# A change to a kernel

A Trainium2 kernel in raw Bass. Each change is traced through the code before it is run; then its result is given, and at the end why.

## The inputs

From the reference program:

~~~python
kernel_name = 'mk_sandwich_d1_jaxref_r8_1482c4'
_drawn_inputs = setup_inputs
def setup_inputs(seed: int=0):
    np.random.seed(seed)
    _w = jnp.asarray
    def _L0_attn_setup():
        import jax, jax.numpy as jnp
        import numpy as np
        B, N, E = (2, 256, 256)
        H, D = (16, 128)
        BASE = 10000.0
        def rope(t, offset=0):
            d = t.shape[-1]
            pos = jnp.arange(t.shape[1], dtype=jnp.float32) + offset
            inv = BASE ** (-jnp.arange(0, d, 2, dtype=jnp.float32) / d)
            ang = pos[:, None] * inv[None, :]
            cos = jnp.cos(ang)[None, :, None, :]
            sin = jnp.sin(ang)[None, :, None, :]
            t1, t2 = (t[..., :d // 2], t[..., d // 2:])
            return jnp.concatenate([t1 * cos - t2 * sin, t2 * cos + t1 * sin], axis=-1)
        key = jax.random.key(seed)
        ks = jax.random.split(key, 6)
        s = lambda k, shape, fan: jax.random.normal(k, shape, jnp.float32) / np.sqrt(fan)
        return {'x': jax.random.normal(ks[0], (B, N, E), jnp.float32), 'Wq': s(ks[1], (H * D, E), E), 'Wkv': s(ks[2], (2 * D, E), E), 'Wkvh': s(ks[3], (2 * H, E), E), 'Wg': s(ks[4], (2 * H, E), E), 'Wout': s(ks[5], (E, H * D), H * D)}
    _L0_attn_in = _L0_attn_setup()
    def _L0_ffn_setup():
        import jax, jax.numpy as jnp
        import numpy as np
        GROUP_SIZE = 64
        def ternary_quant(w_fp32, g=GROUP_SIZE):
            w = w_fp32.astype(jnp.bfloat16)
            w_g = w.reshape(-1, g)
            scale = jnp.clip(jnp.mean(jnp.abs(w_g), axis=-1, keepdims=True), 1e-08, None)
            q = jnp.clip(jnp.round(w_g / scale), -1, 1)
            w_hat = (q * scale).reshape(w.shape)
            return w + jax.lax.stop_gradient(w_hat - w)
        def rms_norm(x):
            eps = jnp.finfo(x.dtype).eps.astype(jnp.float32)
            xf = x.astype(jnp.float32)
            inv = jax.lax.rsqrt(jnp.mean(xf * xf, axis=-1, keepdims=True) + eps)
            return (xf * inv).astype(x.dtype)
        key = jax.random.key(seed)
        k1, k2, k3 = jax.random.split(key, 3)
        B, S, D = (2, 256, 256)
        H = 4 * D
        x = jax.random.normal(k1, (B, S, D), dtype=jnp.float32).astype(jnp.bfloat16)
        w_gate_up = jax.random.normal(k2, (2 * H, D), dtype=jnp.float32) * 0.02
        w_proj = jax.random.normal(k3, (D, H), dtype=jnp.float32) * 0.02
        return {'x': x, 'w_gate_up': w_gate_up, 'w_proj': w_proj}
    _L0_ffn_in = _L0_ffn_setup()
    _d = {'L0_attn_x': _L0_attn_in['x'], 'L0_attn_Wq': _L0_attn_in['Wq'], 'L0_attn_Wkv': _L0_attn_in['Wkv'], 'L0_attn_Wkvh': _L0_attn_in['Wkvh'], 'L0_attn_Wg': _L0_attn_in['Wg'], 'L0_attn_Wout': _L0_attn_in['Wout'], 'L0_ffn_w_gate_up': _L0_ffn_in['w_gate_up'], 'L0_ffn_w_proj': _L0_ffn_in['w_proj']}
    _x0 = _d['L0_attn_x']
    _d['L0_attn_x'] = jax.random.normal(jax.random.fold_in(jax.random.key(seed), 1), (16, 256, 256), dtype=_x0.dtype)
    del _x0
    return _d
def setup_inputs(seed=0):
    import zlib
    import numpy as np
    out = dict(_drawn_inputs(seed))
    spreads = {}
    factors = {}
    for name, (base, spread) in spreads.items():
        noise = np.random.default_rng([zlib.crc32(name.encode()), seed]).standard_normal(out[name].shape)
        drawn = base * np.exp(spread * noise) if base else spread * noise
        out[name] = jnp.asarray(drawn.astype(out[name].dtype))
    for name, factor in factors.items():
        out[name] = (out[name] * factor).astype(out[name].dtype)
    return out
~~~

## The kernel

This version passes the check below. Parts that the changes do not touch are left out, as marked.

~~~python
from contextlib import ExitStack
import numpy as np
import concourse.bass as bass
from concourse import mybir
F32 = mybir.dt.float32
F32R = mybir.dt.float32r
BF16 = mybir.dt.bfloat16
ACT = mybir.ActivationFunctionType
ALU = mybir.AluOpType
AX = mybir.AxisListType
P = 128
BATCH, N, E = 16, 256, 256
H, D = 16, 128
FF = 4 * E
GROUP = 64
# ... lines 16 to 18 left out
NT = N // P
ET = E // P
TILES = BATCH * NT
HP = 2
PAIRS = H // HP
STEPS = BATCH * PAIRS
FT = FF // P
MASKED = -1e30
# ... lines 27 to 34 stand in the diff
FLEAD = 6
FSTART = PAIRS + 3
# ... lines 37 to 39 left out
def sandwich_kernel(nc, x, wq, wkv, wkvh, wg, wout, wgu, wproj, rope, out):
    ctx = ExitStack()
    with ctx:
        def sb(name, shape, dt=F32):
            return ctx.enter_context(nc.sbuf_tensor(name, shape, dt))
# ... lines 45 to 66 stand in the diff
        vals_lo = [sb(f"vals_lo{i}", [P, NT, D], F32R) for i in range(2)]
        vh_col = [sb(f"vh_col{i}", [P, NT, 2 * H]) for i in range(2)]
        o_hi_all = sb("o_hi", [P, 2, HP, N], F32R)
# ... lines 70 to 76 stand in the diff
        used = [0]
        def carve(*shape):
            n = int(np.prod(shape))
            a = arena[:, used[0]:used[0] + n]
            used[0] += n
            assert used[0] <= ARENA
            if len(shape) == 2:
                a = a.rearrange("p (a b) -> p a b", b=shape[1])
            return a
# ... lines 86 to 103 stand in the diff
        kvw = carve(N)
        kv_cum = [carve(N) for _ in range(2)]
        small = carve(128)
# ... lines 107 to 134 stand in the diff
        hid = [carve(FT, N) for _ in range(2)]
        x2n = [carve(NT, E) for _ in range(2)]
        assert used[0] <= y_at
        used[0] = T_at
# ... lines 139 to 141 left out
        assert used[0] <= front_at_word
        used[0] = front_at_word
        squares = [carve(FT, N)]
# ... lines 145 to 151 stand in the diff
        rsum = [small[:, 16 + 4 * i:20 + 4 * i] for i in range(4)]
        rinv = [small[:, 96 + 8 * i:104 + 8 * i] for i in range(4)]
# ... lines 154 to 166 left out
        kh_dram = nc.dram_tensor("kh_rows", [BATCH, H, N], F32, kind="Internal").ap()
        psum = ctx.enter_context(nc.psum_tensor("psum", [P, 8, 512], F32))
        bank = [psum[:, i, :] for i in range(8)]
        Q_BANK, O_BANK, Y_BANK, F_BANK = bank[0], bank[5], bank[6], bank[7]
        S_BANK, PT_BANK = bank[1:3], bank[3:5]
        heads = lambda ap, n: ap.rearrange("p (h n) -> p h n", n=n)
        consts = sem("consts")
# ... lines 174 to 186 stand in the diff
            sem(k) for k in ("v_ready", "v_hi_done", "v_lo_done", "vh_turned", "vh_copied"))
        kh_stored = sem("kh_stored")
# ... lines 189 to 196 stand in the diff
            sem(k) for k in ("s_ready", "s_max", "p_exp", "p_inv", "p_ready"))
        pt_ready, pt_hi_done, pt_lo_done, o_ready, o_hi_done, o_lo_done, y_added = (
            sem(k) for k in ("pt_ready", "pt_hi_done", "pt_lo_done", "o_ready", "o_hi_done", "o_lo_done", "y_added"))
        wt_in = [sem(f"wt_in{i}") for i in range(2)]
        wt_cast, wt_summed, wt_scaled, wt_compared, wt_decided, wt_signed, wt_changed, wt_done, wt_turned, wt_copied = (
            sem(f"wt_{k}") for k in ("cast", "summed", "scaled", "compared", "decided", "signed", "changed", "done",
                                     "turned", "copied"))
        x2_stats, x2_aggr, x2_eps, x2_inv, x2_norm, x2_turned, x2_hi_done, x2_lo_done = (
            sem(f"x2_{k}") for k in ("stats", "aggr", "eps", "inv", "norm", "turned", "hi_done", "lo_done"))
# ... lines 206 to 209 left out
        z_scaled, z_stats, z_aggr, z_eps, z_inv, z_norm, res_done = (
            sem(k) for k in ("z_scaled", "z_stats", "z_aggr", "z_eps", "z_inv", "z_norm", "res_done"))
        stored = [sem(f"stored{i}") for i in range(2)]
        block = ctx.enter_context(nc.Block())
        def at_least(eng, s, value):
            if not (isinstance(value, int) and value <= 0):
                eng.wait_ge(s, value)
        def pair_at(g0, s, lag):
            g = g0 + (s - lag)
            if isinstance(g0, int) and not 0 <= g < STEPS:
                return None
            return g, (s - lag) % PAIRS, s < lag
        def front_at(g0, s, stage):
            if s == FRONT[stage] and not (isinstance(g0, int) and g0 + PAIRS >= STEPS):
                return g0 + PAIRS
# ... lines 225 to 257 left out
        def x_tiles(g0):
            return x_batch(g0, NT * E // PAIRS)
# ... lines 260 to 277 stand in the diff
                i = LATER + s * LATER_A_STEP
                return range(i, min(i + LATER_A_STEP, len(turns)))
            return ()
        @block.sync
        def _(sp):
# ... lines 283 to 291 stand in the diff
            sp.dma_start(X[:, NT:2 * NT, :], tile_rows[:, NT:2 * NT, :]).then_inc(x_second, 16)
            sp.dma_start(stage_q1, q_rows[:, QF:H, :]).then_inc(w_in["q1"], 16)
            sp.dma_start(stage_o, wout.rearrange("(t p) c -> p t c", p=P)).then_inc(w_in["o"], 16)
            sp.dma_start(X[:, 2 * NT:half, :], tile_rows[:, 2 * NT:half, :]).then_inc(x_half, 16)
            kh_flat = kh_dram.rearrange("b h n -> (b h n)")
            gu_rows = wgu.rearrange("(c t p) e -> c p t e", p=P, t=FF // E)
            pr_rows = wproj.rearrange("(c p) f -> c p f", p=P)
            def address(value):
                return value if isinstance(value, int) else sp.snap(value)
            def store_kh(c0, par):
                row = kh_flat[bass.ds(address(c0 * (H * N // PAIRS)), H * N)]
                sp.wait_ge(cum_done, c0 + PAIRS)
                sp.dma_start(row.rearrange("(h n) -> h n", n=N), kv_cum[par][0:H, :]).then_inc(kh_stored, 16)
            def spread_kh(g0, par, s):
# ... lines 306 to 317 stand in the diff
                    if c is not None:
                        at_least(sp, wt_cast, c - 1)
                        if c < CHUNKS - ET:
                            sp.dma_start(w_stage[c % 2].rearrange("p (t e) -> p t e", e=E), gu_rows[c])\
                              .then_inc(wt_in[c % 2], 16)
                        else:
                            sp.dma_start(w_stage[c % 2], pr_rows[c - (CHUNKS - ET)]).then_inc(wt_in[c % 2], 16)
# ... lines 325 to 342 left out
        def _(pool):
# ... lines 344 to 356 left out
            def invert_x(c0):
                pool.wait_ge(ln1_aggr, c0 + PAIRS)
                at_least(pool, ln1_done, c0)
                nc.gpsimd.tensor_tensor(ln1_rstd, ln1_agg[:, :, 1], eps[:, 0:1].to_broadcast([P, NT]), ALU.add)\
                    .then_inc(ln1_eps, PAIRS)
# ... lines 362 to 373 stand in the diff
                    .then_inc(ln2_eps, PAIRS)
                pool.wait_ge(ln2_eps, c0 + PAIRS)
                nc.gpsimd.tensor_tensor(ln2_rstd, ln2_rstd, minus_half[:, 0:NT], ALU.pow).then_inc(ln2_inv, PAIRS)
            def residual(c0):
# ... lines 378 to 390 stand in the diff
                    g, p, _ = at
# ... lines 392 to 407 stand in the diff
                if at:
                    g, p, _ = at
# ... lines 410 to 412 left out
                    nc.gpsimd.tensor_tensor(tb, tb, r.unsqueeze(3).to_broadcast([P, HP, 3, P]), ALU.mult).then_inc(p_ready, 1)
            def weights_scale(g0, s):
                c = chunk_at(g0, s, "scale")
                if c is not None:
                    q, spread = w_signs[c % 2], w_scale[c % 2].unsqueeze(2).to_broadcast([P, FF // GROUP, GROUP])
# ... lines 418 to 424 left out
            def step(u0, s):
# ... lines 426 to 467 left out
                if at:
                    u, i = at
                    pool.wait_ge(z_norm, u * NT + NT)
                    at_least(pool, stored[i], (u - i) * 8)
# ... lines 472 to 478 stand in the diff
                    c0 = tail_at(g0, s, "invert")
                    if c0 is not None:
# ... lines 481 to 498 left out
        def _(pe):
            def three_passes(o, pairs_hi_lo, start=True, stop=True, skip=False):
                passes = [ab for ah, al, bh, bl in pairs_hi_lo for ab in ((ah, bh), (ah, bl), (al, bh))]
                for i, (a, b) in enumerate(passes):
                    last = nc.tensor.matmul(o, a, b, start=start and i == 0, stop=stop and i == len(passes) - 1,
                                            skip_group_check=skip)
                return last
            def turn_weight(i):
                what, _, _, b, left = turns[i]
# ... lines 508 to 524 stand in the diff
                              for j in range(2) for t in range(ET)]
                for o, i_ in blocks:
                    n = i_.shape[0]
                    last = nc.tensor.transpose(o, i_, ident[0:n, 0:n])
                last.then_inc(w_turned, 1)
            def turn_x(c0, par):
                pe.wait_ge(ln1_done, c0 + PAIRS)
                at_least(pe, vh_copied, c0)
                for k in range(ET):
                    for t in range(NT):
                        last = nc.tensor.transpose(F_BANK[:, k * N + t * P:k * N + (t + 1) * P],
                                                   xn[:, t, k * P:(k + 1) * P], ident[:, :])
                last.then_inc(xt_turned, PAIRS)
# ... lines 538 to 552 stand in the diff
                pe.wait_ge(v_lo_done, c0 + PAIRS)
                for t in range(NT):
                    last = nc.tensor.matmul(F_BANK[:, t * 2 * H:(t + 1) * 2 * H], kv_cum[par][0:2 * H, t * P:(t + 1) * P],
                                            ident[0:2 * H, 0:2 * H], start=True, stop=True)
                last.then_inc(vh_turned, PAIRS)
            def project(g0, par, s):
                at = pair_at(g0, s, LAG["project"])
                if at:
                    g, p, _ = at
                    if p == 0:
# ... lines 563 to 573 stand in the diff
                at = pair_at(g0, s, LAG["score"])
                if at:
                    g, p, _ = at
# ... lines 577 to 591 stand in the diff
                    g, p, _ = at
                    tb = T[p % 2]
                    if isinstance(g0, int) and g == 0:
                        pe.wait_ge(w_lo_done, len(turns) - 2)
# ... lines 596 to 713 left out
            def batch(g0, par, steps):
                for s in range(steps):
# ... lines 716 to 723 left out
                    c0 = front_at(g0, s, "turn")
                    if c0 is not None:
                        turn_x(c0, 1 - par)
# ... lines 727 to 737 stand in the diff
                    if c0 is not None:
                        turn_vh(c0, 1 - par)
# ... lines 740 to 743 left out
            turn_x(0, 0)
# ... lines 745 to 750 stand in the diff
        def _(act):
            def weight_hi(i):
                what, hi, _, b, _ = turns[i]
                o, view = turn_target(what, hi)
                act.wait_ge(w_turned, i + 1)
                nc.scalar.activation(o, view(bank[b]), ACT.Copy).then_inc(w_hi_done, 1)
            def split_x(c0, par):
                act.wait_ge(xt_turned, c0 + PAIRS)
# ... lines 759 to 769 stand in the diff
            def values_hi(c0, par):
                act.wait_ge(v_ready, c0 + PAIRS)
                at_least(act, o_ready, c0 - PAIRS)
                nc.scalar.activation(vals_hi[par][:, :, :].rearrange("p t d -> p (t d)"), F_BANK[:, 0:N], ACT.Copy)\
                    .then_inc(v_hi_done, PAIRS)
            def copy_y(c0):
# ... lines 776 to 791 stand in the diff
                    g, p, _ = at
# ... lines 793 to 901 left out
            def batch(g0, par, steps):
                for s in range(steps):
# ... lines 904 to 908 left out
                    split_o(g0, s)
# ... lines 910 to 941 stand in the diff
                o, view = turn_target(what, lo)
# ... lines 943 to 945 left out
            def stats_x(c0):
                xs = x_tiles(c0)
                for t in range(NT):
                    nc.vector.bn_stats(ln1_stat[:, t, :], xs[:, t, :]).then_inc(ln1_stats, PAIRS // NT)
# ... lines 950 to 953 left out
            def norm_x(c0, par):
                xs = x_tiles(c0)
                dve.wait_ge(ln1_inv, c0 + PAIRS)
                at_least(dve, xt_turned, c0)
                for t in range(NT):
                    nc.vector.tensor_scalar(xn[:, t, :], xs[:, t, :], ln1_agg[:, t, 0:1], ln1_rstd[:, t:t + 1],
                                            ALU.subtract, ALU.mult).then_inc(ln1_done, PAIRS // NT)
            def split_x(c0, par):
                dve.wait_ge(xt_hi_done, c0 + PAIRS)
                nc.vector.tensor_tensor(xt_lo[par][:, :, :].rearrange("p k n -> p (k n)"), F_BANK,
# ... lines 964 to 973 stand in the diff
                nc.vector.memset(decay[rows, 0:1], 1.0).then_inc(decay_done, PAIRS // 2)
                nc.vector.reciprocal(decay[rows, 1:N], gate_e[rows, 0:N - 1]).then_inc(decay_done, PAIRS // 2)
# ... lines 976 to 990 left out
            def values_lo(c0, par):
                dve.wait_ge(v_hi_done, c0 + PAIRS)
                nc.vector.tensor_tensor(vals_lo[par][:, :, :].rearrange("p t d -> p (t d)"), F_BANK[:, 0:N],
                                        vals_hi[par][:, :, :].rearrange("p t d -> p (t d)").bitcast(F32), ALU.subtract)\
                    .then_inc(v_lo_done, PAIRS)
# ... lines 996 to 1008 left out
            def norm_y(c0):
                dve.wait_ge(ln2_inv, c0 + PAIRS)
                dve.wait_ge(x1_done, c0 + PAIRS)
# ... lines 1012 to 1025 stand in the diff
                    g, p, _ = at
                    dve.wait_ge(s_ready, head_count(g, j))
# ... lines 1028 to 1030 left out
            def invert_sums(g0, s):
                at = pair_at(g0, s, LAG["softmax"])
                if at:
                    g, p, _ = at
# ... lines 1035 to 1107 left out
            def step(u0, s):
# ... lines 1109 to 1183 left out
                if at:
# ... lines 1185 to 1187 left out
                    for t in range(NT):
                        nc.vector.tensor_scalar(zn[i][:, t, :], z[i][:, t, :], z_agg[:, t, 0:1], z_rstd[:, t:t + 1],
                                                ALU.subtract, ALU.mult).then_inc(z_norm, 1)
            def batch(g0, par, steps):
# ... lines 1192 to 1198 stand in the diff
                        gather_x(c0)
# ... lines 1200 to 1209 stand in the diff
                        weigh_kv(c0)
# ... lines 1211 to 1225 left out
                    split_o(g0, s)
# ... lines 1227 to 1240 stand in the diff
                    weights_sum(g0, s)
# ... lines 1242 to 1253 left out
            split_x(0, 0)
# ... lines 1255 to 1261 stand in the diff
            sum_kv(0, 0)
            over_batches(dve, batch)
            over_units(dve, step)
def rope_tables():
    d = np.arange(0, D, 2, dtype=np.float32)
# ... lines 1267 to 1274 stand in the diff
    import concourse.bacc as bacc
# ... lines 1276 to 1283 left out
~~~

## The check

Each version is built for the chip and then run in the instruction-level simulator with its race detector on. The run must end, and the outputs must be finite and agree with the reference within bounds. A version can fail by a data race, a semaphore race, a deadlock, NaN or inf, wrong values, a read of memory that it has not written, or a refusal by the build. The simulator fills memory that was never written with NaN and refuses most reads of bytes that still belong to an earlier tile.

## Change 1, to the kernel above

~~~diff
--- before.py
+++ after.py
@@ -27,8 +27,8 @@
 ARENA = 15872
 LAG = dict(project=0, swap=0, key=0, rope=1, score=1, softmax=2, turn=3, value=4, out=5)
 DRAIN = LAG["out"] + 3
-FRONT = dict(stats=0, norm=1, turn=2, split=3, keys=3, gates=4, decay=4, coef=5, weigh=5, sums=5,
-             key_rope=5, store=6, values=5, split_values=6, turn_vh=6, copy_vh=7)
+FRONT = dict(stats=0, norm=1, turn=1, split=2, keys=2, key_angles=3, gates=3, gate_exp=4, decay=4, coef=5,
+             key_rope=4, store=6, values=5, split_values=6, turn_vh=6, copy_vh=7)
 TAIL = dict(copy=5, stats=6, invert=6, norm=7, add=7)
 FLAG = dict(stats=0, norm=1, turn=1, up=2, sum=3, down=3, z=3)
 FDRAIN = FLAG["z"]
@@ -45,22 +45,22 @@
         def sem(name):
             return ctx.enter_context(nc.semaphore(name))
         X = sb("X", [P, TILES, E])
-        wq_hi = sb("wq_hi", [P, ET, H, D], F32R)
-        wq_lo = sb("wq_lo", [P, ET, H, D], F32R)
-        wkv_hi = sb("wkv_hi", [P, ET, 2 * D], F32R)
-        wkv_lo = sb("wkv_lo", [P, ET, 2 * D], F32R)
-        whg_hi = sb("whg_hi", [P, ET, P], F32R)
-        whg_lo = sb("whg_lo", [P, ET, P], F32R)
+        wq_hi = sb("wq_hi", [P, ET, PAIRS, 2, P], F32R)
+        wq_lo = sb("wq_lo", [P, ET, PAIRS, 2, P], F32R)
+        wk_hi = sb("wk_hi", [P, ET, 2, P], F32R)
+        wk_lo = sb("wk_lo", [P, ET, 2, P], F32R)
+        wvg_hi = sb("wvg_hi", [P, ET, 2 * P], F32R)
+        wvg_lo = sb("wvg_lo", [P, ET, 2 * P], F32R)
         wo_hi = sb("wo_hi", [P, H, E], F32R)
         wo_lo = sb("wo_lo", [P, H, E], F32R)
-        tables = sb("tables", [P, 4, N])
+        tables = sb("tables", [P, 6, N])
         ident = sb("ident", [P, P])
         ident_bf = sb("ident_bf", [P, P], BF16)
         mask_bf = sb("mask_bf", [P, HP * P], BF16)
         ones = sb("ones", [P, 1])
         minus_half = sb("minus_half", [P, NT])
         eps = sb("eps", [P, 1])
-        cosq, sinq, cosk, sink = (tables[:, i, :] for i in range(4))
+        cosq, sinq, cosk, sink = tables[:, 0, :], tables[:, 1:3, :], tables[:, 3, :], tables[:, 4:6, :]
         xt_hi = [sb(f"xt_hi{i}", [P, ET, N], F32R) for i in range(2)]
         xt_lo = [sb(f"xt_lo{i}", [P, ET, N], F32R) for i in range(2)]
         vals_hi = [sb(f"vals_hi{i}", [P, NT, D], F32R) for i in range(2)]
@@ -70,7 +70,6 @@
         o_lo_all = sb("o_lo", [P, 2, HP, N], F32R)
         o_hi = [o_hi_all[:, i, :, :] for i in range(2)]
         o_lo = [o_lo_all[:, i, :, :] for i in range(2)]
-        spare = sb("spare", [P, 2 * NT * E])
         pt_split = sb("pt_split", [P, 2, 2, 6 * P], F32R)
         pt_hi, pt_lo = ([pt_split[:, j, i, :] for i in range(2)] for j in range(2))
         arena = sb("arena", [P, ARENA])
@@ -86,18 +85,20 @@
         rope_at = used[0]
         q_rot = [carve(HP, N) for _ in range(2)]
         q_cos = [carve(HP, N) for _ in range(2)]
-        q_swap = [carve(HP, N) for _ in range(2)]
-        kh_all = [carve(HP, N) for _ in range(4)]
+        q_sin = [carve(HP, N) for _ in range(2)]
+        kh_all = [carve(N) for _ in range(4)]
+        keys = [carve(2, N) for _ in range(2)]
         y_at = used[0]
         y_sb = carve(NT, E)
         y_norm = carve(NT, E)
         T_at = used[0]
         T = [carve(HP, 3 * P) for _ in range(2)]
+        k_head_at = used[0]
         k_head = [carve(HP, N) for _ in range(2)]
-        carve(4 * P)
+        k_cos = carve(2, N)
         front_at_word = used[0]
         xn = carve(NT, E)
-        k_cos, k_swap = carve(N), carve(N)
+        k_sin = carve(2, N)
         gate_e = carve(N)
         decay = carve(N)
         coef = carve(N)
@@ -107,28 +108,28 @@
         w_stage_at = used[0]
         w_stage = [carve(FF) for _ in range(2)]
         w_signs1, w_bf2 = carve(FF // 2), carve(FF // 2)
-        keys_at = used[0]
-        keys = [carve(N) for _ in range(2)][::-1]
-        carve(N)
+        stage_end = used[0]
+        w_tern2 = carve(FF // 2)
         w_small = carve(64)
         small3 = carve(64)
         used[0] = y_at
-        stage_kv = carve(2, E)
+        stage_kv = carve(3, E)
         stage_hg = carve(E)
         QF = 4
-        stage_q0 = spare[:, 0:QF * E].rearrange("p (h e) -> p h e", e=E)
+        used[0] = T_at
+        stage_q0 = carve(QF, E)
+        assert used[0] <= k_head_at
         used[0] = w_stage_at
         stage_q1 = carve(H - QF, E)
-        assert used[0] <= keys_at
+        assert used[0] <= stage_end
         stage_o = X[:, TILES // 2:, :].rearrange("p t e -> p (t e)").rearrange("p (t c) -> p t c", t=ET)
-        wgu_t = wq_hi[:, :, :, :].rearrange("p k h d -> p k (h d)")
-        wpr_t = wq_lo[:, 0, :, :].rearrange("p h d -> p (h d)").rearrange("p (f e) -> p f e", e=E)
+        wgu_t = wq_hi[:, :, :, :, :].rearrange("p k a b c -> p k (a b c)")
+        wpr_t = wq_lo[:, 0, :, :, :].rearrange("p a b c -> p (a b c)").rearrange("p (f e) -> p f e", e=E)
         used[0] = front_at_word
         w_other = carve(FF // 2).bitcast(BF16)
         w_bf = [carve(FF // 2).bitcast(BF16) for _ in range(2)] + [w_bf2.bitcast(BF16)]
         w_signs = [carve(FF // 2).bitcast(BF16), w_signs1.bitcast(BF16)]
-        used[0] = keys_at + N
-        w_tern = [tables[:, 2:4, :].rearrange("p a n -> p (a n)").bitcast(BF16), carve(FF // 2).bitcast(BF16)]
+        w_tern = [tables[:, 4:6, :].rearrange("p a n -> p (a n)").bitcast(BF16), w_tern2.bitcast(BF16)]
         w_sums, w_half = w_small[:, 0:16], w_small[:, 16:24].bitcast(BF16)
         w_scale = [w_small[:, 24 + 8 * i:32 + 8 * i].bitcast(BF16) for i in range(2)]
         used[0] = rope_at
@@ -145,7 +146,7 @@
         sums = [carve(N) for _ in range(2)]
         used[0] = w_stage_at
         squares.append(carve(FT, N))
-        res = [spare[:, i * NT * E:(i + 1) * NT * E].rearrange("p (t e) -> p t e", e=E) for i in range(2)]
+        res = [y_sb, y_norm]
         x2_hi, x2_lo = xt_hi, xt_lo
         ht_hi, ht_lo = ([w[:, i * FT:(i + 1) * FT, :] for i in range(2)] for w in (wo_hi, wo_lo))
         nmax = [small[:, 4 * i:4 * i + 4] for i in range(4)]
@@ -174,13 +175,13 @@
         zeroed = sem("zeroed")
         tables_in = sem("tables_in")
         x_first, x_second, x_half, x_rest = (sem(f"x_{k}") for k in ("first", "second", "half", "rest"))
-        w_in = {k: sem(f"w_in_{k}") for k in ("q0", "q1", "kv", "hg", "o")}
+        w_in = {k: sem(f"w_in_{k}") for k in ("q0", "q1", "k", "vg", "o")}
         w_turned, w_hi_done, w_lo_done = sem("w_turned"), sem("w_hi_done"), sem("w_lo_done")
         ln1_stats, ln1_aggr, ln1_eps, ln1_inv, ln1_done = (
             sem(f"ln1_{k}") for k in ("stats", "aggr", "eps", "inv", "done"))
         xt_turned, xt_hi_done, xt_lo_done = sem("xt_turned"), sem("xt_hi_done"), sem("xt_lo_done")
-        kg_ready, k_swapped, k_cos_done, k_sin_done, k_ready = (
-            sem(k) for k in ("kg_ready", "k_swapped", "k_cos_done", "k_sin_done", "k_ready"))
+        k_projected, g_projected, k_cos_done, k_sin_done, k_ready = (
+            sem(k) for k in ("k_projected", "g_projected", "k_cos_done", "k_sin_done", "k_ready"))
         gate_exp, gate_one, decay_done, coef_done, kvw_done, cum_done = (
             sem(k) for k in ("gate_exp", "gate_one", "decay_done", "coef_done", "kvw_done", "cum_done"))
         v_ready, v_hi_done, v_lo_done, vh_turned, vh_copied = (
@@ -189,8 +190,7 @@
         y_copied, ln2_stats, ln2_aggr, ln2_eps, ln2_inv = (
             sem(k) for k in ("y_copied", "ln2_stats", "ln2_aggr", "ln2_eps", "ln2_inv"))
         ln2_done, x1_done = sem("ln2_done"), sem("x1_done")
-        q_ready, q_swapped, q_cosined, q_sined, q_roped = (
-            sem(k) for k in ("q_ready", "q_swapped", "q_cosined", "q_sined", "q_roped"))
+        q_ready, q_cosined, q_sined, q_roped = (sem(k) for k in ("q_ready", "q_cosined", "q_sined", "q_roped"))
         kh_in = [sem(f"kh_in{i}") for i in range(4)]
         k_scaled = sem("k_scaled")
         s_ready, s_max, p_exp, p_inv, p_ready = (
@@ -260,18 +260,19 @@
         def x_batch(u, size=NT * E):
             flat = X[:, :, :].rearrange("p t e -> p (t e)")
             return flat[:, bass.ds(u * size, NT * E)].rearrange("p (t e) -> p t e", e=E)
-        turns = [("kv", wkv_hi, wkv_lo, 0, 0), ("hg", whg_hi, whg_lo, 1, 0)]
+        turns = [("k", wk_hi, wk_lo, 0, 0), ("vg", wvg_hi, wvg_lo, 1, 0)]
         turns += [(("q", 2 * i), wq_hi, wq_lo, 3 + i % 4, i - 1 if i > 3 else 0) for i in range(H // 2)]
         LATER, LATER_A_STEP = 2 + QF // 2, 4
         turns += [(("o", 2 * i), wo_hi, wo_lo, 3 + (H // 2 + i) % 4, H // 2 + i - 1) for i in range(H // 2)]
+        VG = D + 4 * H
         def turn_target(what, w):
-            if what == "kv":
-                return w[:, :, :], lambda b: b.rearrange("p (k c) -> p k c", k=ET)
-            if what == "hg":
-                return w[:, :, 0:4 * H], lambda b: b[:, 0:ET * 4 * H].rearrange("p (k c) -> p k c", k=ET)
+            if what == "k":
+                return w[:, :, :, :], lambda b: b.rearrange("p (k a d) -> p k a d", k=ET, a=2)
+            if what == "vg":
+                return w[:, :, 0:VG], lambda b: b[:, 0:ET * VG].rearrange("p (k c) -> p k c", k=ET)
             kind, h = what
             if kind == "q":
-                return w[:, :, h:h + 2, :], lambda b: b.rearrange("p (k h d) -> p k h d", k=ET, h=2)
+                return w[:, :, h // HP, :, :], lambda b: b.rearrange("p (k a d) -> p k a d", k=ET, a=2)
             return w[:, h:h + 2, :], lambda b: b.rearrange("p (h e) -> p h e", h=2)
         def later_turns(g0, s):
             if isinstance(g0, int) and g0 == 0:
@@ -283,9 +284,12 @@
             tile_rows = x.rearrange("b (t p) e -> p (b t) e", p=P)
             half = TILES // 2
             sp.dma_start(X[:, 0:NT, :], tile_rows[:, 0:NT, :]).then_inc(x_first, 16)
-            sp.dma_start(stage_kv, wkv.rearrange("(t p) e -> p t e", p=P)).then_inc(w_in["kv"], 16)
-            sp.dma_start(stage_hg[0:2 * H, :], wkvh).then_inc(w_in["hg"], 16)
-            sp.dma_start(stage_hg[2 * H:4 * H, :], wg).then_inc(w_in["hg"], 16)
+            k_halves = wkv[0:D, :].rearrange("(a d) e -> d a e", a=2)
+            for j in range(2):
+                sp.dma_start(stage_kv[j * D // 2:(j + 1) * D // 2, 0:2, :], k_halves).then_inc(w_in["k"], 16)
+            sp.dma_start(stage_kv[:, 2, :], wkv[D:2 * D, :]).then_inc(w_in["vg"], 16)
+            sp.dma_start(stage_hg[0:2 * H, :], wkvh).then_inc(w_in["vg"], 16)
+            sp.dma_start(stage_hg[2 * H:4 * H, :], wg).then_inc(w_in["vg"], 16)
             q_rows = wq.rearrange("(t p) e -> p t e", p=P)
             sp.dma_start(stage_q0, q_rows[:, 0:QF, :]).then_inc(w_in["q0"], 16)
             sp.dma_start(tables[:, :, :], rope).then_inc(tables_in, 16)
@@ -306,12 +310,13 @@
                 at = pair_at(g0, s, LAG["project"])
                 if at:
                     g, p, _ = at
-                    row = kh_flat[bass.ds(address(g0 * (H * N // PAIRS) + p * HP * N), HP * N)]
                     at_least(sp, k_scaled, g - 3)
                     if p == 0:
                         sp.wait_ge(kh_stored, g0 * (16 // PAIRS) + 16)
-                    sp.dma_start(kh_all[p % 4], row.rearrange("(h n) -> h n", n=N).partition_broadcast(P))\
-                      .then_inc(kh_in[p % 4], 16)
+                    for j in range(HP):
+                        row = kh_flat[bass.ds(address(g0 * (H * N // PAIRS) + (p * HP + j) * N), N)]
+                        sp.dma_start(kh_all[p % 4][j * (P // HP):(j + 1) * (P // HP), :], row.partition_broadcast(P // HP))\
+                          .then_inc(kh_in[p % 4], 16)
             def batch(g0, par, steps):
                 for s in range(steps):
                     c = chunk_at(g0, s, "load")
@@ -362,12 +367,10 @@
                 pool.wait_ge(ln1_eps, c0 + PAIRS)
                 nc.gpsimd.tensor_tensor(ln1_rstd, ln1_rstd, minus_half[:, 0:NT], ALU.pow).then_inc(ln1_inv, PAIRS)
             def key_rope(c0, par):
-                pool.wait_ge(k_swapped, c0 + PAIRS)
-                nc.gpsimd.tensor_tensor(k_swap, k_swap, sink, ALU.mult).then_inc(k_sin_done, PAIRS)
+                pool.wait_ge(k_cos_done, c0 + PAIRS)
                 pool.wait_ge(k_sin_done, c0 + PAIRS)
-                pool.wait_ge(k_cos_done, c0 + PAIRS)
                 at_least(pool, k_scaled, c0 - PAIRS)
-                nc.gpsimd.tensor_tensor(keys[par], k_cos, k_swap, ALU.add).then_inc(k_ready, PAIRS)
+                nc.gpsimd.tensor_tensor(keys[par], k_cos, k_sin, ALU.add).then_inc(k_ready, PAIRS)
             def invert_y(c0):
                 pool.wait_ge(ln2_aggr, c0 + PAIRS)
                 nc.gpsimd.tensor_tensor(ln2_rstd, ln2_agg[:, :, 1], eps[:, 0:1].to_broadcast([P, NT]), ALU.add)\
@@ -378,13 +381,6 @@
                 pool.wait_ge(ln2_done, c0 + 2 * PAIRS)
                 xs = x_tiles(c0)
                 nc.gpsimd.tensor_tensor(xs, xs, y_norm, ALU.add).then_inc(x1_done, PAIRS)
-            def queries_sin(g0, s):
-                at = pair_at(g0, s, LAG["rope"])
-                if at:
-                    g, p, _ = at
-                    swap, spread = q_swap[p % 2], sinq.unsqueeze(1).to_broadcast([P, HP, N])
-                    pool.wait_ge(q_swapped, g + 1)
-                    nc.gpsimd.tensor_tensor(swap, swap, spread, ALU.mult).then_inc(q_sined, 1)
             def queries_add(g0, s):
                 at = pair_at(g0, s, LAG["rope"])
                 if at:
@@ -392,16 +388,16 @@
                     pool.wait_ge(q_sined, g + 1)
                     pool.wait_ge(q_cosined, g + 1)
                     at_least(pool, s_ready, (g - 2) * HP + HP)
-                    nc.gpsimd.tensor_tensor(q_rot[p % 2], q_cos[p % 2], q_swap[p % 2], ALU.add).then_inc(q_roped, 1)
+                    nc.gpsimd.tensor_tensor(q_rot[p % 2], q_cos[p % 2], q_sin[p % 2], ALU.add).then_inc(q_roped, 1)
             def scale_keys(g0, par, s):
                 at = pair_at(g0, s, LAG["key"])
                 if at:
                     g, p, _ = at
                     if p == 0:
                         pool.wait_ge(k_ready, g0 + PAIRS)
-                    pool.wait_ge(kh_in[p % 4], (g0 + p // 4 * 4) * 4 + 16)
+                    pool.wait_ge(kh_in[p % 4], (g0 + p // 4 * 4) * 4 * HP + 16 * HP)
                     at_least(pool, s_ready, (g - 2) * HP + HP)
-                    nc.gpsimd.tensor_tensor(k_head[p % 2], keys[par].unsqueeze(1).to_broadcast([P, HP, N]), kh_all[p % 4],
+                    nc.gpsimd.tensor_tensor(k_head[p % 2], keys[par], kh_all[p % 4].unsqueeze(1).to_broadcast([P, 2, N]),
                                             ALU.mult).then_inc(k_scaled, 1)
             def normalise(g0, s):
                 at = pair_at(g0, s, LAG["softmax"])
@@ -472,7 +468,6 @@
                     nc.gpsimd.tensor_tensor(res[i], zn[i], x_batch(u), ALU.add).then_inc(res_done, 1)
             def batch(g0, par, steps):
                 for s in range(steps):
-                    queries_sin(g0, s)
                     queries_add(g0, s)
                     scale_keys(g0, par, s)
                     normalise(g0, s)
@@ -508,17 +503,20 @@
                 kind = what if isinstance(what, str) else what[0]
                 at_least(pe, w_lo_done, left)
                 came = ("q0" if what[1] < QF else "q1") if kind == "q" else kind
-                pe.wait_ge(w_in[came], 32 if kind == "hg" else 16)
+                pe.wait_ge(w_in[came], {"k": 32, "vg": 48}.get(kind, 16))
                 b = bank[b]
-                if kind == "kv":
-                    blocks = [(b[:, (k * 2 + t) * P:(k * 2 + t + 1) * P], stage_kv[:, t, k * P:(k + 1) * P])
-                              for k in range(ET) for t in range(2)]
-                elif kind == "hg":
-                    blocks = [(b[:, k * 4 * H:(k + 1) * 4 * H], stage_hg[0:4 * H, k * P:(k + 1) * P]) for k in range(ET)]
+                if kind == "k":
+                    blocks = [(b[:, (k * 2 + i) * P:(k * 2 + i + 1) * P], stage_kv[:, i, k * P:(k + 1) * P])
+                              for k in range(ET) for i in range(2)]
+                elif kind == "vg":
+                    blocks = [x for k in range(ET) for x in (
+                        (b[:, k * VG:k * VG + D], stage_kv[:, 2, k * P:(k + 1) * P]),
+                        (b[:, k * VG + D:(k + 1) * VG], stage_hg[0:4 * H, k * P:(k + 1) * P]))]
                 elif kind == "q":
                     stage, first = (stage_q0, what[1]) if what[1] < QF else (stage_q1, what[1] - QF)
-                    blocks = [(b[:, (k * 2 + j) * P:(k * 2 + j + 1) * P], stage[:, first + j, k * P:(k + 1) * P])
-                              for k in range(ET) for j in range(2)]
+                    halves = b.rearrange("p (k a j d) -> p k j a d", k=ET, a=2, j=HP)
+                    blocks = [(halves[:, k, j, :, :], stage[:, first + j, k * P:(k + 1) * P])
+                              for k in range(ET) for j in range(HP)]
                 else:
                     blocks = [(b[:, (j * ET + t) * P:(j * ET + t + 1) * P],
                                stage_o[:, t, (what[1] + j) * D:(what[1] + j + 1) * D])
@@ -538,15 +536,21 @@
             def project_keys(c0, par):
                 pe.wait_ge(xt_lo_done, c0 + PAIRS)
                 xs = [(xt_hi[par][:, k, :], xt_lo[par][:, k, :]) for k in range(ET)]
-                three_passes(F_BANK[:, 0:N], [(wkv_hi[:, k, 0:D], wkv_lo[:, k, 0:D], *xs[k]) for k in range(ET)])
-                three_passes(F_BANK[:, N:2 * N], [(whg_hi[:, k, :], whg_lo[:, k, :], *xs[k]) for k in range(ET)])\
-                    .then_inc(kg_ready, PAIRS)
+                for i in range(2):
+                    last = three_passes(F_BANK[:, i * N:(i + 1) * N],
+                                        [(wk_hi[:, k, i, :], wk_lo[:, k, i, :], *xs[k]) for k in range(ET)])
+                last.then_inc(k_projected, PAIRS)
+            def project_gates(c0, par):
+                pe.wait_ge(k_sin_done, c0 + PAIRS)
+                xs = [(xt_hi[par][:, k, :], xt_lo[par][:, k, :]) for k in range(ET)]
+                three_passes(F_BANK[:, N:2 * N], [(wvg_hi[:, k, P:2 * P], wvg_lo[:, k, P:2 * P], *xs[k]) for k in range(ET)])\
+                    .then_inc(g_projected, PAIRS)
             def project_values(c0, par):
                 pe.wait_ge(kvw_done, c0 + PAIRS)
                 for t in range(NT):
                     last = three_passes(F_BANK[:, t * D:(t + 1) * D], [
                         (xt_hi[par][:, k, t * P:(t + 1) * P], xt_lo[par][:, k, t * P:(t + 1) * P],
-                         wkv_hi[:, k, D:2 * D], wkv_lo[:, k, D:2 * D]) for k in range(ET)])
+                         wvg_hi[:, k, 0:D], wvg_lo[:, k, 0:D]) for k in range(ET)])
                 last.then_inc(v_ready, PAIRS)
             def turn_vh(c0, par):
                 pe.wait_ge(cum_done, c0 + PAIRS)
@@ -563,11 +567,10 @@
                         pe.wait_ge(xt_lo_done, g0 + PAIRS)
                     if isinstance(g0, int) and g0 == 0:
                         pe.wait_ge(w_lo_done, 3 + p)
-                    at_least(pe, q_cosined, g)
-                    for j in range(HP):
-                        h = p * HP + j
-                        last = three_passes(Q_BANK[:, j * N:(j + 1) * N],
-                                            [(wq_hi[:, k, h, :], wq_lo[:, k, h, :], xt_hi[par][:, k, :],
+                    at_least(pe, q_sined, g)
+                    for i in range(2):
+                        last = three_passes(Q_BANK[:, i * N:(i + 1) * N],
+                                            [(wq_hi[:, k, p, i, :], wq_lo[:, k, p, i, :], xt_hi[par][:, k, :],
                                               xt_lo[par][:, k, :]) for k in range(ET)])
                     last.then_inc(q_ready, 1)
             def score(g0, par, s):
@@ -577,15 +580,18 @@
                     q, kt = q_rot[p % 2], k_head[p % 2]
                     pe.wait_ge(q_roped, g + 1)
                     pe.wait_ge(k_scaled, g + 1)
+                    half = D // 2
                     for j in range(HP):
-                        sj = S_BANK[j]
                         at_least(pe, p_exp, head_count(g - 1, j))
-                        nc.tensor.matmul(sj[:, P:3 * P], ident_bf[:, :], mask_bf[:, :], start=True, stop=False,
+                        nc.tensor.matmul(S_BANK[j][:, P:3 * P], ident_bf[:, :], mask_bf[:, :], start=True, stop=False,
                                          skip_group_check=True)
-                        nc.tensor.matmul(sj[:, 0:2 * P], q[:, j, P:N], kt[:, j, :], start=False, stop=True,
-                                         skip_group_check=True)
-                        nc.tensor.matmul(sj[:, 2 * P:3 * P], q[:, j, 0:P], kt[:, j, 0:P], start=False, stop=True,
-                                         skip_group_check=True).then_inc(s_ready, 1)
+                    for cols, ns, m in ((slice(0, 2 * P), slice(P, N), N), (slice(2 * P, 3 * P), slice(0, P), P)):
+                        for i in range(2):
+                            for j in range(HP):
+                                rows = slice(j * half, (j + 1) * half)
+                                last = nc.tensor.matmul(S_BANK[j][:, cols], q[rows, i, ns], kt[rows, i, 0:m], start=False,
+                                                        stop=i == 1, skip_group_check=True)
+                    last.then_inc(s_ready, HP)
             def turn(g0, par, s):
                 at = pair_at(g0, s, LAG["turn"])
                 if at:
@@ -727,11 +733,14 @@
                     c0 = front_at(g0, s, "values")
                     if c0 is not None:
                         project_values(c0, 1 - par)
+                    c0 = front_at(g0, s, "gates")
+                    if c0 is not None:
+                        project_gates(c0, 1 - par)
+                    if isinstance(g0, int) and g0 + s == 0:
+                        project_values(0, 0)
                     for i in later_turns(g0, s):
                         turn_weight(i)
                     if isinstance(g0, int) and g0 + s == 0:
-                        project_values(0, 0)
-                    if isinstance(g0, int) and g0 + s == 1:
                         turn_vh(0, 0)
                     project_out(g0, par, s)
                     c0 = front_at(g0, s, "turn_vh")
@@ -745,6 +754,7 @@
             for i in range(2, LATER):
                 turn_weight(i)
             project_keys(0, 0)
+            project_gates(0, 0)
             over_batches(pe, batch)
             over_units(pe, step)
         @block.scalar
@@ -759,11 +769,8 @@
                 at_least(act, q_ready, c0 - PAIRS)
                 nc.scalar.activation(xt_hi[par][:, :, :].rearrange("p k n -> p (k n)"), F_BANK, ACT.Copy)\
                     .then_inc(xt_hi_done, PAIRS)
-            def keys_and_gates(c0, par):
-                act.wait_ge(kg_ready, c0 + PAIRS)
-                at_least(act, k_ready, c0)
-                nc.scalar.activation(k_swap[0:D // 2, :], F_BANK[D // 2:D, 0:N], ACT.Copy).then_inc(k_swapped, PAIRS // 2)
-                nc.scalar.activation(k_swap[D // 2:D, :], F_BANK[0:D // 2, 0:N], ACT.Copy).then_inc(k_swapped, PAIRS // 2)
+            def gates(c0, par):
+                act.wait_ge(g_projected, c0 + PAIRS)
                 at_least(act, decay_done, c0)
                 nc.scalar.activation(gate_e[0:2 * H, :], F_BANK[2 * H:4 * H, N:2 * N], ACT.Exp, scale=-1.0)\
                     .then_inc(gate_exp, PAIRS)
@@ -776,16 +783,6 @@
                 act.wait_ge(y_added, c0 + PAIRS)
                 act.wait_ge(ln2_done, c0 + PAIRS)
                 nc.scalar.activation(y_sb.rearrange("p t e -> p (t e)"), Y_BANK, ACT.Copy).then_inc(y_copied, PAIRS)
-            def swap(g0, s):
-                at = pair_at(g0, s, LAG["swap"])
-                if at:
-                    g, p, _ = at
-                    half = D // 2
-                    act.wait_ge(q_ready, g + 1)
-                    at_least(act, q_roped, g - 1)
-                    flat = q_swap[p % 2].rearrange("p h n -> p (h n)")
-                    nc.scalar.activation(flat[0:half, :], Q_BANK[half:D, :], ACT.Copy)
-                    nc.scalar.activation(flat[half:D, :], Q_BANK[0:half, :], ACT.Copy).then_inc(q_swapped, 1)
             def exponent(g0, s):
                 at = pair_at(g0, s, LAG["softmax"])
                 if at:
@@ -910,32 +907,31 @@
                     c0 = front_at(g0, s, "split")
                     if c0 is not None:
                         split_x(c0, 1 - par)
-                    c0 = front_at(g0, s, "gates")
-                    if c0 is not None:
-                        keys_and_gates(c0, 1 - par)
+                    c0 = front_at(g0, s, "gate_exp")
+                    if c0 is not None:
+                        gates(c0, 1 - par)
                     c0 = front_at(g0, s, "split_values")
                     if c0 is not None:
                         values_hi(c0, 1 - par)
-                    swap(g0, s)
                     weights_cast(g0, s)
                     early_unit_step(g0, s, step)
+                    if isinstance(g0, int) and g0 + s == 0:
+                        values_hi(0, 0)
                     for i in later_turns(g0, s):
                         weight_hi(i)
-                    if isinstance(g0, int) and g0 + s == 0:
-                        values_hi(0, 0)
                     weights_copy(g0, s)
             weight_hi(0)
             weight_hi(1)
             split_x(0, 0)
             for i in range(2, LATER):
                 weight_hi(i)
-            keys_and_gates(0, 0)
+            gates(0, 0)
             over_batches(act, batch)
             over_units(act, step)
         @block.vector
         def _(dve):
-            nc.vector.memset(whg_hi[:, :, 4 * H:P].bitcast(F32), 0.0).then_inc(ln2_done, PAIRS)
-            nc.vector.memset(whg_lo[:, :, 4 * H:P].bitcast(F32), 0.0).then_inc(x1_done, PAIRS)
+            nc.vector.memset(wvg_hi[:, :, VG:2 * P].bitcast(F32), 0.0).then_inc(ln2_done, PAIRS)
+            nc.vector.memset(wvg_lo[:, :, VG:2 * P].bitcast(F32), 0.0).then_inc(x1_done, PAIRS)
             nc.vector.memset(ones[:, :], 1.0)
             def weight_lo(i):
                 what, hi, lo, b, _ = turns[i]
@@ -964,10 +960,16 @@
                                         xt_hi[par][:, :, :].rearrange("p k n -> p (k n)").bitcast(F32), ALU.subtract)\
                     .then_inc(xt_lo_done, PAIRS)
             rows = slice(0, 2 * H)
-            def keys_cos(c0):
+            def key_angles(c0):
+                dve.wait_ge(k_projected, c0 + PAIRS)
+                at_least(dve, k_ready, c0)
+                nc.vector.tensor_tensor(k_cos, heads(F_BANK, N), cosk.unsqueeze(1).to_broadcast([P, 2, N]), ALU.mult)\
+                    .then_inc(k_cos_done, PAIRS)
+                for i in range(2):
+                    nc.vector.tensor_tensor(k_sin[:, i, :], F_BANK[:, (1 - i) * N:(2 - i) * N], sink[:, i, :], ALU.mult)\
+                        .then_inc(k_sin_done, PAIRS // 2)
+            def gates_one(c0):
                 dve.wait_ge(gate_exp, c0 + PAIRS)
-                at_least(dve, k_ready, c0)
-                nc.vector.tensor_tensor(k_cos, F_BANK[:, 0:N], cosk, ALU.mult).then_inc(k_cos_done, PAIRS)
                 nc.vector.tensor_scalar(gate_e[rows, :], gate_e[rows, :], 1.0, None, ALU.add).then_inc(gate_one, PAIRS)
             def decays(c0):
                 dve.wait_ge(gate_one, c0 + PAIRS)
@@ -1012,14 +1014,16 @@
                 for t in range(NT):
                     nc.vector.tensor_scalar(y_norm[:, t, :], y_sb[:, t, :], ln2_agg[:, t, 0:1], ln2_rstd[:, t:t + 1],
                                             ALU.subtract, ALU.mult).then_inc(ln2_done, PAIRS // NT)
-            def queries_cos(g0, s):
+            def query_angles(g0, s):
                 at = pair_at(g0, s, LAG["rope"])
                 if at:
                     g, p, _ = at
-                    dve.wait_ge(q_swapped, g + 1)
+                    dve.wait_ge(q_ready, g + 1)
                     at_least(dve, q_roped, g - 1)
-                    nc.vector.tensor_tensor(q_cos[p % 2], heads(Q_BANK, N), cosq.unsqueeze(1).to_broadcast([P, HP, N]),
+                    nc.vector.tensor_tensor(q_cos[p % 2], heads(Q_BANK, N), cosq.unsqueeze(1).to_broadcast([P, 2, N]),
                                             ALU.mult).then_inc(q_cosined, 1)
+                    nc.vector.tensor_tensor(q_sin[p % 2][:, 0, :], Q_BANK[:, N:2 * N], sinq[:, 0, :], ALU.mult)
+                    nc.vector.tensor_tensor(q_sin[p % 2][:, 1, :], Q_BANK[:, 0:N], sinq[:, 1, :], ALU.mult).then_inc(q_sined, 1)
             def maxima(g0, s, j):
                 at = pair_at(g0, s, LAG["score"])
                 if at:
@@ -1192,7 +1196,7 @@
                 if isinstance(g0, int) and g0 == 0:
                     dve.wait_ge(x_second, 16)
                 for s in range(steps):
-                    queries_cos(g0, s)
+                    query_angles(g0, s)
                     c0 = front_at(g0, s, "stats")
                     if c0 is not None:
                         stats_x(c0)
@@ -1200,10 +1204,9 @@
                     c0 = front_at(g0, s, "norm")
                     if c0 is not None:
                         norm_x(c0, 1 - par)
-                    c0 = front_at(g0, s, "gates")
-                    if c0 is not None:
-                        keys_cos(c0)
-                        decays(c0)
+                    c0 = front_at(g0, s, "key_angles")
+                    if c0 is not None:
+                        key_angles(c0)
                     c0 = front_at(g0, s, "coef")
                     if c0 is not None:
                         coefs(c0)
@@ -1227,14 +1230,18 @@
                     c0 = front_at(g0, s, "split")
                     if c0 is not None:
                         split_x(c0, 1 - par)
+                    c0 = front_at(g0, s, "decay")
+                    if c0 is not None:
+                        gates_one(c0)
+                        decays(c0)
                     c0 = front_at(g0, s, "split_values")
                     if c0 is not None:
                         values_lo(c0, 1 - par)
+                    if isinstance(g0, int) and g0 + s == 0:
+                        values_lo(0, 0)
                     for i in later_turns(g0, s):
                         weight_lo(i)
                     if isinstance(g0, int) and g0 + s == 0:
-                        values_lo(0, 0)
-                    if isinstance(g0, int) and g0 + s == 1:
                         copy_vh(0, 0)
                     weights_change(g0, s)
                     weights_finish(g0, s)
@@ -1255,7 +1262,8 @@
             for i in range(2, LATER):
                 weight_lo(i)
             dve.wait_ge(tables_in, 16)
-            keys_cos(0)
+            key_angles(0)
+            gates_one(0)
             decays(0)
             coefs(0)
             weigh_kv(0)
@@ -1267,8 +1275,9 @@
     inv = (ROPE_BASE ** (-d.astype(np.float64) / D)).astype(np.float32)
     ang = (np.arange(N, dtype=np.float32)[None, :] * inv[:, None]).astype(np.float64)
     cos, sin = np.cos(ang), np.sin(ang)
-    c, s = np.concatenate([cos, cos]), np.concatenate([-sin, sin])
-    return np.stack([c, s, c / np.sqrt(D), s / np.sqrt(D)], axis=1).astype(np.float32)
+    c, s = np.concatenate([cos, cos]), np.concatenate([sin, sin])
+    r = np.sqrt(D)
+    return np.stack([c, -s, s, c / r, -s / r, s / r], axis=1).astype(np.float32)
 _INS = ["L0_attn_x", "L0_attn_Wq", "L0_attn_Wkv", "L0_attn_Wkvh", "L0_attn_Wg", "L0_attn_Wout", "L0_ffn_w_gate_up",
         "L0_ffn_w_proj"]
 def kernel(**inputs):
~~~

### Trace

1. Hunks in order.
- FRONT is retimed: turn 1, split 2, keys 2, key_angles 3, gates 3, gate_exp 4, key_rope 4. The `weigh` and `sums` keys are dropped.
- Weights: `wq_*` are reshaped by pair and half, `wk_*` and `wvg_*` replace `wkv_*` and `whg_*`, and `tables` grows to 6 rows.
- `spare` is removed. `q_sin` replaces `q_swap`, `kh_all` shrinks, and `keys` move below `y_at`. `k_cos` takes the old pad and `k_sin` follows `xn`.
- Staging moves, `w_tern` moves, and `res = [y_sb, y_norm]`.
- Semaphores: `k_projected`, `g_projected`, `w_in` k/vg; the swap semaphores go.
- SP: duplicated key halves and two kh broadcasts per pair. Pool: sine multiplies removed.
- PE: split key and gate projection, 64-row score matmuls. ACT: swaps removed. DVE: angle products.
- Batch 0 moves value work to step 0. The rope table has six rows.

2. Arena. `kh_all` 4*256 plus `keys` 2*512 is 2048 words, as the old `kh_all` was. `k_cos` is 512, equal to `carve(4 * P)`. `k_sin` is 512, equal to the old pair. `stage_kv` 768 plus `stage_hg` 256 is 1024, ending at `T_at`. `stage_q0` is 1024 within T's 1536. `stage_q1` is 12*256 = 3072 = 1024+1024+512+512, exactly `stage_end`. The total falls by 256 words.

3. Does the staged data outlive its overlay? T is first written by softmax work two steps into batch 0, reached only through scores that PE issues after turns 2 and 3 have read `stage_q0`. The `stage_kv` turns are 0 and 1, before any y. Both close.

4. Weight layouts. For q, a bank is (k, a, j, d) = 2*2*2*64 = 512. Head j goes to `halves[:, k, j, :, :]`, so column j*64+d of half a holds head j, dimension a*64+d. The copy view (k a d), d=128, matches. The output is a [P, 2, 64] view against a [128, 128] input with equal element counts; the Trainium skill does not say a builder rejects that, so a little doubt stays. For vg, VG = 192 and two blocks take 384 columns. Gates land at columns 32..63 of `wvg[..., P:2P]`, hence in the rows where ACT reads `F_BANK[2 * H:4 * H, N:2 * N]`. Columns 192..255 are memset.

5. DMA counts. k has two DMAs and a wait of 32; vg has three and 48. `kh_in`: each use adds 32. Pair 0 waits 32, pair 4 waits 4*8+32 = 64, and batch 1 pair 0 waits 64+32 = 96, the third use of slot 0. All are full counts, and `k_scaled, g - 3` frees the slot before it is refilled.

6. Rope. First half: t1*c + t2*(-s), from `Q_BANK[:, N:2 * N]` times `sinq[:, 0, :]`, which is table row 1 = -s. Second half: t2*c + t1*s. Keys use rows 3, 4 and 5, scaled. PE reuses Q_BANK after `q_sined`, incremented by the last DVE reader. The arithmetic holds.

7. Scores. Head 0 uses rows 0..63 into bank 1, head 1 rows 64..127 into bank 2. The PSUM page's danger is different row tiles writing one bank; each bank here gets one row tile after a full-array mask. The mask's start clears the whole bank, so columns 0..127 are overwritten at i=0 and added to at i=1. `last.then_inc(s_ready, HP)` sits on the final matmul, and the Trainium skill (TensorE page) states that matmuls complete in order. Pair 0 gives 2, enough for both heads.

8. F_BANK. Keys fill both halves. `key_angles` reads after `k_projected`, and `project_gates` overwrites N:2N only after `k_sin_done` = c0+8 (4+4). ACT exp waits `g_projected`. Values overwrite after `kvw_done`, downstream of exp. `turn_x` at step 1 waits `vh_copied`; for batch 1 this needs `copy_vh(0, 0)`, now in step 0 on DVE. Value work in step 0 is ordered values, hi, lo, `turn_vh`, copy on the three engines, with no cycle in the printed lines.

9. Do `keys` collide? `key_rope` waits `k_scaled, c0 - PAIRS`, so the previous user of that parity is done. `x2n` now overlays `keys`, last read at step 7 of the last batch; unit work starts at step 11 (`FSTART = PAIRS + 3`). The dropped `weigh` key: `weigh_kv(c0)` stands under the `coef` test. A user of `sums` would be in left-out lines; nothing printed shows one.

10. `res` now occupies `y_sb` and `y_norm`. When is y last used? DRAIN = 8, so the last batch (g0 = 120) runs steps 0..15. The last pair's output projection is at step 7+5 = 12. The tail follows at 8+5 = 13 for `copy_y` into `y_sb`, 14 for statistics, and 15 for `norm_y`, which reads `y_sb` and writes `y_norm`, and for `residual`, which reads `y_norm`.

11. When is `res` first written? `early_unit_step` is called inside the batch loop, and FSTART = 11. Its body is left out, but by the constants unit 0 has stage z (`FLAG` z=3) at step 14 and unit 1 at step 15. On Pool the whole guard is printed: `pool.wait_ge(z_norm, u * NT + NT)` and `at_least(pool, stored[i], (u - i) * 8)`. For unit 0 this is z_norm >= 2 and no stored wait.

12. Is there an indirect order? `z_norm` reaches 2 from DVE at step 14. DVE issues `norm_y(120)` only at step 15, after it. Pool's write of `res[0]` therefore depends on nothing that follows the y_sb reads in `norm_y`. On Pool, `residual`, with its `ln2_done` wait, comes at step 15, after the write of unit 0. The chain from `norm_y` back to Pool goes through `ln2_inv`, which Pool signals at step 14; it orders the read after that power op, not against the later `res[0]` write. The former layout kept FFN buffers out of the y words (`assert used[0] <= y_at`) and `res` in `spare`, so this overlap is new.

13. What happens: Pool writes unit 0's result into `y_sb` while batch 15's y is still to be normalised by DVE. If Pool wins, batch 15 is also wrong; either way the accesses are unordered. `y_norm` for unit 1 around step 15 is close as well, depending on Pool's unseen order.

14. Weighing: layouts, counts and PSUM order close. Left are the `res`/`y_sb` overlap, dependent on the left-out `early_unit_step` body, and slight doubt about the transpose view. The forecast is a data race between Pool's `res[0]` write and DVE's read of `y_sb` in the last batch's drain.

Verdict before the run: it fails with a data race (chance of passing: 36 in 100).

### Result

The version failed with a data race.

~~~text
RaceCondition: Single-core race (core 0)
WRITE(arena) without proper synchronization with prior op READ(arena) which is DVE instruction #2159, but this WRITE is only synchronized with DVE instructions through #2158.
Prior Instruction I-7026 : DVE TensorScalarPtr out=[dt.float32@arena_set+5632:[[15872, 128], [1, 256]]] in=[dt.float32@arena_set+5120:[[15872, 128], [1, 256]], dt.float32@arena_set+11854:[[15872, 128], [1, 1]], dt.float32@arena_set+11858:[[15872, 128], [1, 1]]] op0=AluOpType.subtract reverse0=False op1=AluOpType.mult reverse1=False apply_transpose=False is_tensor_scalar_addr=False is_scalar_tensor_tensor=False is_tensor_tensor_scan=False negate_second_output=False  update:S[ln2_done]+=4
Current Instruction I-958 :  PL TensorTensor wait:S[z_norm]>=2 out=[dt.float32@arena_set+5120:[[15872, 128], [1, 512]]] in=[dt.float32@arena_set+8192:[[15872, 128], [1, 512]], dt.float32@X_set:[[8192, 128], [1, 512]]] op=AluOpType.add  update:S[res_done]++1
~~~

## Trying a fix

Trace step 12 found it: Pool's I-958 writes `res[0]` at word 5120, `y_sb`, after `z_norm` >= 2; DVE #2159 in `norm_y` still reads it. `res` needs words 13952 to 14976, above `squares[1]`.

~~~diff
--- before.py
+++ after.py
@@ -147,5 +147,5 @@
         used[0] = w_stage_at
         squares.append(carve(FT, N))
-        res = [y_sb, y_norm]
+        res = [carve(NT, E) for _ in range(2)]
         x2_hi, x2_lo = xt_hi, xt_lo
         ht_hi, ht_lo = ([w[:, i * FT:(i + 1) * FT, :] for i in range(2)] for w in (wo_hi, wo_lo))
~~~

After `squares[1]`, `used[0]` is 11904 + 2048 = 13952, so the two results cover exactly `w_signs1` and `w_bf2` and touch no y word. Both are weight conversion buffers; unit 0's `z_norm` likely follows the down matmuls, which need every converted chunk, so their accesses should be ordered first. That chain and any carve in lines 154 to 166 are unseen. Wrong values hidden behind the race are a smaller risk. Chance of passing: 84 in 100.

The patched version passed the check.

The pass confirms that both results fit at words 13952 to 14976 and that the ordering there holds in the simulator; the patched version was not run on a chip. That unit 0's write follows all weight work was a guess at left-out lines. The patch cures the fault by separating the buffers, adds no wait and keeps the removal of `spare`; only the sharing of the y words is given up. "Needs words 13952 to 14976" is too strong: buffers outside the arena, as in `spare` before, would avoid the y words too.

## Why change 1 failed

The deciding rule is the check's race rule: a write must be ordered after the earlier reads of its bytes. The Trainium skill's architecture page also says that engines run in parallel and that unsynchronised access to the same memory is a real hazard. Before the change, `res` lay in `spare`, which no y work touched. On a chip `norm_y` could read the result of unit 0 as y (not run).

The trace in hindsight. Steps 10 to 13 decided it: the same buffer, the same Pool wait and the same DVE reader.

Step 1 is too broad in "Batch 0 moves value work to step 0": `project_values(0, 0)`, `values_hi(0, 0)` and `values_lo(0, 0)` already ran under `g0 + s == 0`. Only `turn_vh` and `copy_vh` moved from step 1.

Steps 10 and 11 took step numbers from `tail_at` and `early_unit_step`, both left out. Step 12 assumed Pool's order at step 14. The message confirms the missing order, not those numbers.

The doubt over the transpose's output view is settled for the simulator's build. The second overlap that step 13 names, `y_norm` for unit 1, was not reported on its own; the patched version removes it as well.

To carry over. When a change gives an output buffer the words of another stage's buffer, find the last accesses of the old data and check that they are ordered before the new write, by a wait of the writer or through a chain of engines. The drain of the last batch needs this most where the next phase starts early.
